# A change to a kernel

A Trainium2 kernel in raw Bass for eight cores. Each change is traced through the code before it is run; then its result is given, and at the end why.

## The inputs

The reference program's inputs, by name, type and shape, before any split over the cores:

~~~text
L0_attn_hidden_states: float32 [4, 4096, 1024]
L0_attn_Wqkv_kernel: float32 [1024, 3072]
L0_attn_Wqkv_bias: float32 [3072]
L0_attn_Wo_kernel: float32 [1024, 1024]
L0_attn_Wo_bias: float32 [1024]
L0_attn_rope_cache: float32 [256, 32, 2]
L0_ffn_W_r: float32 [1024, 1024]
L0_ffn_W_k: float32 [1024, 1024]
L0_ffn_W_v: float32 [1024, 1024]
L0_ffn_mu_r: float32 [1024]
L0_ffn_mu_k: float32 [1024]
~~~

## The kernel

This version passes the check below. Parts that the changes do not touch are left out, as marked.

~~~python
import numpy as np
import ml_dtypes
import concourse.bass as bass
import concourse.mybir as mybir
from concourse.bass_utils import run_bass_kernel_spmd
from contextlib import ExitStack
F32 = mybir.dt.float32
F16 = mybir.dt.float16
BF16 = mybir.dt.bfloat16
AF = mybir.ActivationFunctionType
ALU = mybir.AluOpType
AX = mybir.AxisListType
AP = bass.AP
NH, HD, DM = 16, 64, 1024
NT = 18
FIRST, LAST = 2, 17
GROUPS = {1: [[0, 1], [2, 3, 4, 5], [6, 7, 8, 9], [10, 11, 12, 13], [14, 15, 16, 17]],
          3: [[2, 3], [4, 5, 6, 7], [8, 9, 10, 11], [12, 13, 14, 15], [16, 17]]}
BLOCKS = {1: ["k0", "r0", "k1", "v0", "r1", "v1", "k2", "r2", "v2", "k3", "r3", "v3", "k4", "r4", "v4"],
          3: ["k0", "r0", "v0", "k1", "r1", "v1", "k2", "r2", "v2", "k3", "r3", "v3", "k4", "r4", "v4"]}
# ... lines 21 to 27 stand in the diff
        n, kn = 0, {"k": 0, "r": 0, "v": 0}
        for b in BLOCKS[st]:
            kind, g = b[0], int(b[1:])
            subs = range(8) if kind == "k" else [(i, js) for i in range(len(GROUPS[st][g])) for js in range(2)]
            for s in subs:
                order[st, kind, g, s] = n
                kind_no[st, kind, g, s] = kn[kind]
                n += 1
                kn[kind] += 1
        for kind in "krv":
            kind_no[st, kind, "all"] = kn[kind]
    return order, kind_no
UN, UK = units_of_ffn()
ORDER_KIND = {st: [None] * sum(1 for key in UN if key[0] == st) for st in GROUPS}
for _key, _n in UN.items():
    ORDER_KIND[_key[0]][_n] = (_key[1], UK[_key])
LN_LIST = [(1, t) for t in range(NT)] + [(2, t) for t in range(8)] + [(2, "H")] + [(2, t) for t in range(8, NT)]
LN_LIST += [(3, t) for t in range(FIRST, LAST + 1)]
LN = {key: n for n, key in enumerate(LN_LIST)}
PE_TRANSPOSED = 6
def tp_of(key):
# ... lines 49 to 55 stand in the diff
    count, at = [0] * 8, {}
    for ph, t in plan:
        count[slot(ph, t)] += 16
        at[ph, t] = count[slot(ph, t)]
    return at
BY_POOL = [(2, t) for t in range(NT)] + [(3, t) for t in range(FIRST, FIRST + 8)]
LD = slot_counts([(1, t) for t in range(NT)] + [(3, t) for t in range(FIRST + 8, LAST + 1)])
LD.update(slot_counts(BY_POOL))
STO = slot_counts([(1, t) for t in range(NT)] + [(3, t) for t in range(FIRST, LAST + 1)])
STO.update(slot_counts([(2, t) for t in range(FIRST, LAST + 1)]))
# ... lines 66 to 70 left out
def units_of_step(t):
# ... lines 72 to 79 left out
    if 1 <= t - 4 <= LAST:
# ... lines 81 to 84 left out
U2, EA, EO = {}, {}, {}
U2_LIST = []
for _t in range(STEPS):
    for _u in units_of_step(_t):
        if _u is not None:
            key = (_t,) + _u
            U2[key] = len(U2_LIST)
            U2_LIST.append(key)
            if _u[0] in "bo":
                EO[key] = len(EO) + 1
            else:
                EA[key] = len(EA) + 1
def kv_slot(t):
# ... lines 98 to 108 stand in the diff
    wqkvb_d = dt("wqkvb", [1, 3 * DM], F32, kind="ExternalInput").ap()
    bvt_d = dt("bvt", [128, 8], F32, kind="ExternalInput").ap()
    wo_d = dt("wo", [DM, DM], F32, kind="ExternalInput").ap()
    wob_d = dt("wob", [1, DM], F32, kind="ExternalInput").ap()
    wr_d = dt("wr", [DM, DM], F32, kind="ExternalInput").ap()
    wk_d = dt("wk", [DM, DM], F32, kind="ExternalInput").ap()
    wv_d = dt("wv", [DM, DM], F32, kind="ExternalInput").ap()
    mu_d = dt("mu", [128, 16], F32, kind="ExternalInput").ap()
    cs_d = dt("cs", [128, 2, 3, 64], F32, kind="ExternalInput").ap()
    ident_d = dt("identx", [128, 128], F16, kind="ExternalInput").ap()
    gates_d = dt("gates", [128, 3, 256], BF16, kind="ExternalInput").ap()
    bsel_d = dt("bsel", [128, 1], F32, kind="ExternalInput").ap()
# ... lines 121 to 130 stand in the diff
    gates_sb = sb("gates_sb", [128, 3, 256], BF16)
    mu_sb = sb("mu_sb", [128, 16], F32)
    negmu = sb("negmu", [128, 16], F32)
    bsel_sb = sb("bsel_sb", [128, 1], F32)
# ... lines 135 to 140 stand in the diff
    kq = sb("kq", [128, NT + 1, 2], F32)
    cb = sb("cb", [128, NT], F32)
    cbt = sb("cbt", [128, 2], F32)
    nrm = sb("nrm", [128, NH], F32)
# ... lines 145 to 162 stand in the diff
    with ExitStack() as s2:
        for n, s, d in ATT_TILES:
            att[n] = s2.enter_context(nc.sbuf_tensor(n, s, d))
    pj = st.enter_context(nc.psum_tensor("pj", [128, 2, 512], F32))
    pv = st.enter_context(nc.psum_tensor("pv", [128, 2, 512], F32))
    sc = st.enter_context(nc.psum_tensor("sc", [128, 2, 1024], F32))
    def bank(st_, n):
        b = (n + (2 if st_ == 3 else 0)) % 8
        if b < 2:
            return pj[:, b, :]
# ... lines 173 to 179 stand in the diff
        names += [f"{n}_{stg}" for n in ("pc", "mxk", "mxr", "mk", "mr", "mv", "ek", "er", "sq", "ev", "rd")]
    names += ["mu", "ea", "eo", "kb", "qb", "rk", "rq", "sqk", "sqq", "one", "kn", "qn", "nw", "nr", "kq", "cb", "zero",
# ... lines 182 to 198 stand in the diff
            s = n % 4
            g.wait_ge(S["stt"], n + 1)
# ... lines 201 to 224 stand in the diff
        for gr in (2, 3, 4):
# ... lines 226 to 237 stand in the diff
            g.wait_ge(S[sto_sem(1, t)], STO[1, t])
            load(2, t)
        for t in range(2):
            rstd(LN[2, t])
# ... lines 242 to 251 stand in the diff
            g.wait_ge(S[sto_sem(1, t)], STO[1, t])
            load(2, t)
        def stabiliser(i):
            a, b, c = window(i)
            g.wait_ge(S["kq"], i + 2)
            step(g.tensor_scalar(cbt[:, 0:1], kq[:, a, 0:1], kq[:, b, 0:1], kq[:, c, 0:1], ALU.max, ALU.max))
            g.wait_ge(S["pl"], own[0])
            step(g.tensor_tensor(cbt[:, 1:2], cbt[:, 0:1], kq[:, i + 1, 1:2], ALU.mult))
            g.wait_ge(S["pl"], own[0])
# ... lines 261 to 271 stand in the diff
            if FIRST <= t - 5 <= LAST:
                j = t - 5
                g.wait_ge(S["eo"], EO[t - 1, "o", 1])
# ... lines 275 to 281 stand in the diff
            if t == 18:
                for u in (2, 3):
                    rstd(LN[3, u])
            if t == 19:
                for u in (4, 5):
                    rstd(LN[3, u])
            if 1 <= t - 2 <= LAST:
                stabiliser(t - 2)
            if 10 <= t + 3 < NT:
                g.wait_ge(S[sto_sem(2, t - 5)], STO[2, t - 5])
                load(2, t + 3)
            if t >= 15:
                g.wait_ge(S[sto_sem(2, t - 5)], STO[2, t - 5])
                g.wait_ge(S[sto_sem(2, t - 13)], STO[2, t - 13])
                load(3, t - 13)
            if t == 6:
# ... lines 298 to 314 stand in the diff
        g.wait_ge(S[sto_sem(2, 9)], STO[2, 9])
# ... lines 316 to 324 stand in the diff
            src = x0_d if ph == 1 else xscr
            y.dma_start(xtile(ph, t), src[t * 128:(t + 1) * 128, :]).then_inc(S[ld_sem(ph, t)], 16)
        def ffn_transpose(stg, t):
            p = next(i for i, pr in enumerate(PAIRS[stg]) if t in pr[1])
            o = 16 + 128 * PAIRS[stg][p][1].index(t)
            y.wait_ge(S["ap"], LN[stg, t] + 1)
            if p >= 2:
                y.wait_ge(S[f"mxr_{stg}"], p - 1)
                y.wait_ge(S[f"pc_{stg}"], p)
            y.dma_start(lnf[:, p % 2, :, o:o + 128], ln_tm[:, LN[stg, t] % 2, :], transpose=True
                        ).then_inc(S[tp_of((stg, t))[0]], 16)
        def ffn_store(stg, t):
            g = next(i for i, tl in enumerate(GROUPS[stg]) if t in tl)
            y.wait_ge(S[f"rd_{stg}"], UK[stg, "v", g, (GROUPS[stg][g].index(t), 1)] + 1)
            dst = xscr[t * 128:(t + 1) * 128, :] if stg == 1 else out_d[(t - FIRST) * 128:(t - FIRST + 1) * 128, :]
            y.dma_start(dst, xtile(stg, t)).then_inc(S[sto_sem(stg, t)], 16)
# ... lines 341 to 345 left out
        def ffn_sync(stg):
            for g in range(len(GROUPS[stg])):
                for t in GROUPS[stg][g]:
                    ffn_store(stg, t)
                for t in GROUPS[stg][g]:
                    if t + 8 <= LAST:
# ... lines 352 to 355 left out
                if stg == 1 and g == 3:
                    for t in range(2):
                        y.wait_ge(S["ap"], LN[2, t] + 1)
                        if t == 0:
                            y.wait_ge(S["mxr_1"], len(PAIRS[1]))
                        y.dma_start(att["ln2fm"][:, t % 2, :, :], ln_tm[:, LN[2, t] % 2, :], transpose=True
                                    ).then_inc(S[tp_of((2, t))[0]], 16)
        ffn_sync(1)
        for t in range(STEPS):
            if 1 <= t <= NT + 1:
# ... lines 366 to 368 left out
                y.dma_start(nall[:, :, :], AP(nscr.tensor, 256 * (t - 1), [[0, 128], [2, 128], [1, 2]])
                            ).then_inc(S["nr"], 16)
            if t >= 1 and t + 1 < NT:
                y.wait_ge(S["ap"], LN[2, t + 1] + 1)
                y.wait_ge(S["mu"], U2[t - 1, "v", 1] + 1)
                y.dma_start(att["ln2fm"][:, (t + 1) % 2, :, :], ln_tm[:, LN[2, t + 1] % 2, :], transpose=True
                            ).then_inc(S[tp_of((2, t + 1))[0]], 16)
# ... lines 376 to 384 stand in the diff
                if t >= 5:
                    y.wait_ge(S["score"], 8 * (t - 4))
                if t == 0:
                    y.wait_ge(S["mu"], 1)
                y.dma_start(att["kT"][:, kv_slot(t), :, :], att["krot"][:, :], transpose=True).then_inc(S["tk"], 16)
            if 1 <= t < NT:
                y.wait_ge(S["rq"], t)
                if t >= 5:
                    y.wait_ge(S["score"], 8 * (t - 4))
                y.dma_start(att["qT"][:, t % 4, :, :], att["qrot"][:, :], transpose=True).then_inc(S["tq"], 16)
            if t <= NT:
                y.wait_ge(S["kn"], min(t + 1, NT))
                if t >= 2:
                    y.wait_ge(S["qn"], t - 1)
                y.dma_start(nscr[t:t + 1, :].rearrange("a (p b) -> (a p) b", b=2), knq[:, t, :]
# ... lines 400 to 407 stand in the diff
                        y.wait_ge(S["tk"], 16 * NT)
                        y.wait_ge(S["tq"], 16 * (NT - 1))
                        y.wait_ge(S["mu"], U2[LAST, "v", 1] + 1)
                    ffn_transpose(3, u)
        for t in (6, 7):
            ffn_transpose(3, t)
        ffn_sync(3)
        for t in range(LAST - 7, LAST + 1):
            y.wait_ge(S[sto_sem(3, t)], STO[3, t])
    def transposed(a, t):
        p = t // 2
        a.wait_ge(S["tpe"], t + 1)
# ... lines 420 to 422 left out
        a.activation(lnf[:, p % 2, :, 16 + 128 * (t % 2):144 + 128 * (t % 2)],
                     sc[:, t % 2, :].rearrange("p (c n) -> p c n", c=8), AF.Copy).then_inc(S["tev"], 1)
    def ffn_act(a, stg):
        for b in BLOCKS[stg]:
            kind, g = b[0], int(b[1:])
# ... lines 428 to 431 left out
            if stg == 1 and b == "r0":
                for t in range(4, PE_TRANSPOSED):
                    transposed(a, t)
            if kind == "k":
                kf = kfb[g % 2]
                for j in range(8):
# ... lines 438 to 442 left out
                    a.activation(kf[:, j, 0:n], bank(stg, UN[stg, "k", g, j])[:, 0:n], AF.Relu
# ... lines 444 to 447 left out
                                     ).then_inc(S[f"sq_{stg}"], 1)
                a.wait_ge(S[f"ek_{stg}"], UK[stg, "k", g, 7] + 1)
                a.activation(kf[:, 6:8, 0:n], kf[:, 6:8, 0:n], AF.Square).then_inc(S[f"sq_{stg}"], 1)
            elif kind == "r":
                for i in range(len(GROUPS[stg][g])):
                    for js in range(2):
                        a.wait_ge(S[f"mr_{stg}"], UK[stg, "r", g, (i, js)] + 1)
# ... lines 455 to 461 stand in the diff
            a.dma_start(xtile(1, t), x0_d[t * 128:(t + 1) * 128, :]).then_inc(S[ld_sem(1, t)], 16)
        load(0)
        load(1)
        a.dma_start(ident[:, :], ident_d).then_inc(S["idn"], 16)
        load(2)
        load(3)
        for o, i in ((mu_sb[:, :], mu_d), (bsel_sb[:, :], bsel_d), (gates_sb[:, :, :], gates_d)):
            a.dma_start(o, i).then_inc(S["cst"], 16)
        a.dma_start(t_sb[:, 0, 0:384], cs_d.rearrange("p a b d -> p (a b d)")).then_inc(S["cst"], 16)
        for t in range(4, 8):
            load(t)
        ffn_act(a, 1)
        for t in range(STEPS):
            i = t - 3
            for n in range(8):
                if 1 <= i <= LAST:
                    p = 8 * (i - 1) + n
# ... lines 479 to 487 stand in the diff
                u = un[n] if n < len(un) else None
                if u is not None and u[0] in "kqv":
                    name, js = u
                    key = (t, name, js)
                    src = pj[:, U2[key] % 2, :]
                    a.wait_ge(S["mu"], U2[key] + 1)
                    if name == "k":
# ... lines 495 to 497 left out
                        dst = att["k_tm"][:, 512 * js:512 * (js + 1)]
                    elif name == "q":
# ... lines 500 to 502 left out
                        dst = att["q_tm"][:, 512 * js:512 * (js + 1)]
                    else:
                        if t == 0:
                            a.wait_ge(S["zero"], 1)
                        if t >= 5:
                            a.wait_ge(S["pvd"], 8 * (t - 4))
                        dst = AP(att["vaug"], kv_slot(t) * NH * 65 + 65 * 8 * js, [[6 * NH * 65, 128], [65, 8], [1, 64]])
                    a.activation(dst, src, AF.Copy).then_inc(S["ea"], 1)
                if n == 3 and t < NT:
# ... lines 512 to 514 left out
                    a.activation(att["sqn"][:, :], att["k_tm"][:, :], AF.Square).then_inc(S["sqk"], 1)
                if n == 5 and 1 <= t < NT:
                    a.wait_ge(S["qb"], t)
                    a.wait_ge(S["kn"], t + 1)
                    a.activation(att["sqn"][:, :], att["q_tm"][:, :], AF.Square).then_inc(S["sqq"], 1)
# ... lines 520 to 524 left out
    def stats(v, key):
        n = LN[key]
        ph, t = key
        if t == "H":
# ... lines 529 to 537 left out
    def apply(v, key):
        n = LN[key]
        x = xtile(2, 1) if key[1] == "H" else xtile(*key)
        v.wait_ge(S["rs"], n + 1)
        if n >= 2:
            sem, val = tp_of(LN_LIST[n - 2])
            v.wait_ge(S[sem], val)
        v.tensor_scalar(ln_tm[:, n % 2, :], x, mv[:, n % 4, 0:1], mv[:, n % 4, 3:4], ALU.subtract, ALU.mult
                        ).then_inc(S["ap"], 1)
    def mix_delta(v, stg, p):
        g, tl, o = PAIRS[stg][p]
        b = p % 2
        col = AP(lnf, b * 8 * 272 + 15, [[2 * 8 * 272, 128], [272, 8], [1, 1]])
        end = AP(lnf, (1 - b) * 8 * 272 + 271, [[2 * 8 * 272, 128], [272, 8], [1, 1]])
        for t in tl:
            sem, val = tp_of((stg, t))
            v.wait_ge(S[sem], val)
        if stg == 1 and p == 0:
            v.memset(col, 0.0).then_inc(S["pc_1"], 1)
        elif stg == 3 and p == 0:
            v.wait_ge(S["hc"], 1)
            v.tensor_copy(col, AP(hcol, 0, [[8, 128], [1, 8], [1, 1]])).then_inc(S["pc_3"], 1)
        elif tl[0] == FIRST:
            v.wait_ge(S["cst"], 64)
            v.tensor_scalar(col, end, bsel_sb[:, 0:1], None, ALU.mult).then_inc(S[f"pc_{stg}"], 1)
        else:
            v.tensor_copy(col, end).then_inc(S[f"pc_{stg}"], 1)
        v.wait_ge(S[f"pc_{stg}"], p + 1)
        step(v.tensor_tensor(d_fm[:, :, :], lnf[:, b, :, 16:272], lnf[:, b, :, 15:271], ALU.subtract))
# ... lines 567 to 573 stand in the diff
            if g >= 2:
                last = 7 if which == "k" else (len(GROUPS[stg][g - 2]) - 1, 1)
                v.wait_ge(S[f"m{which}_{stg}"], UK[stg, which, g - 2, last] + 1)
        for c in range(lo, hi):
            inst = v.scalar_tensor_tensor(dst[:, c, o:o + 256], d_fm[:, c, :], negmu[:, moff + c:moff + c + 1],
                                          lnf[:, b, c, 16:272], ALU.mult, ALU.add)
        if hi == 8:
            inst.then_inc(S[f"mx{which}_{stg}"], 1)
# ... lines 582 to 590 left out
    def v_block(v, stg, g):
        n = len(GROUPS[stg][g])
        def residual(i, js):
            u = UK[stg, "v", g, (i, js)]
            x = xtile(stg, GROUPS[stg][g][i])[:, 512 * js:512 * (js + 1)]
            v.wait_ge(S[f"ev_{stg}"], u + 1)
            v.scalar_tensor_tensor(x, t_sb[:, u % 2, :], 0.25, x, ALU.mult, ALU.add).then_inc(S[f"rd_{stg}"], 1)
        before = None
        for i in range(n):
            for js in range(2):
                u = UK[stg, "v", g, (i, js)]
                v.wait_ge(S[f"er_{stg}"], UK[stg, "r", g, (i, js)] + 1)
# ... lines 603 to 609 stand in the diff
                    residual(*before)
                before = (i, js)
        residual(*before)
    def ffn_groups(v, stg):
        G = GROUPS[stg]
        for g in range(len(G)):
            v_block(v, stg, g)
# ... lines 617 to 624 left out
    def vector_program(v):
# ... lines 626 to 633 left out
        v.wait_ge(S["cst"], 64)
        step(v.tensor_scalar(negmu[:, :], mu_sb[:, :], 1.0, None, ALU.subtract))
        v.tensor_copy(rt[:, 0, :, :], AP(t_sb, 0, [[1024, 128], [64, 3], [1, 64]]))
        v.tensor_scalar(rt[:, 1, :, 0:32], AP(t_sb, 192, [[1024, 128], [64, 3], [1, 32]]), -1.0, None, ALU.mult)
        step(v.tensor_copy(rt[:, 1, :, 32:64], AP(t_sb, 224, [[1024, 128], [64, 3], [1, 32]])))
        mix(v, 1, 0)
        norm_pair(v, 1, 4, 5)
        mix(v, 1, 1)
        mix(v, 1, 2)
        ffn_groups(v, 1)
        v.wait_ge(S["mr_1"], UK[1, "r", "all"])
        v.wait_ge(S["mk_1"], UK[1, "k", "all"])
        v.memset(att["bo16"][:, :], 0.0)
        v.memset(AP(att["vaug"], 64, [[6 * NH * 65, 128], [65, 6 * NH], [1, 1]]), 1.0).then_inc(S["zero"], 1)
# ... lines 648 to 654 stand in the diff
        def norm(i, r):
            q = 4 * (i - 1) + r
            src = lambda off, w: AP(pv, (q % 2) * 512 + off, [[1024, 128], [65, 4], [1, w]])
            v.wait_ge(S["pvd"], 8 * (i - 1) + 2 * r + 2)
            step(v.tensor_scalar(zs[:, 0, :], src(64, 1), 1e-30, None, ALU.max))
            v.wait_ge(S["dve"], own[0])
            step(v.reciprocal(zs[:, 1, :], zs[:, 0, :]))
# ... lines 662 to 664 left out
            v.tensor_tensor(AP(att["attn_tm"], (i % 2) * DM + 256 * r, [[2 * DM, 128], [64, 4], [1, 64]]), src(0, 64),
                            AP(zs, 4, [[8, 128], [1, 4], [0, 64]]), ALU.mult).then_inc(S["nm"], 1)
        heads = lambda tl, off: AP(tl, off, [[DM, 128], [128, 8], [64, 2], [1, 64]])
        swapped = lambda tl: AP(tl, 32, [[DM, 128], [64, 16], [-32, 2], [1, 32]])
        halves = lambda tl: AP(tl, 0, [[DM, 128], [64, 16], [32, 2], [1, 32]])
        def rope_products(t, src):
            par = 2 if t == 1 else t % 2
            step(v.tensor_tensor(heads(att["t1"], 0), heads(src, 0),
                                 AP(rt, par * 64, [[384, 128], [0, 8], [0, 2], [1, 64]]), ALU.mult))
            step(v.tensor_tensor(halves(att["t2"]), swapped(src),
                                 AP(rt, 192 + par * 64, [[384, 128], [0, 16], [32, 2], [1, 32]]), ALU.mult))
        def k_bias(t):
            v.wait_ge(S["ea"], EA[t, "k", 1])
            if t == 0:
                v.wait_ge(S["gb"], 16)
            v.tensor_tensor(att["k_tm"][:, :], att["k_tm"][:, :], att["bqk"][:, DM:2 * DM], ALU.add
                            ).then_inc(S["kb"], 1)
        def k_rope_a(t):
            v.wait_ge(S["kb"], t + 1)
            rope_products(t, att["k_tm"])
        def k_rope_b(t):
# ... lines 686 to 688 left out
            v.tensor_tensor(att["krot"][:, :], att["t1"][:, :], att["t2"][:, :], ALU.add).then_inc(S["rk"], 1)
        def q_bias(t):
            v.wait_ge(S["ea"], EA[t, "q", 1])
            v.tensor_tensor(att["q_tm"][:, :], att["q_tm"][:, :], att["bqk"][:, 0:DM], ALU.add
                            ).then_inc(S["qb"], 1)
        def q_rope_a(t):
            v.wait_ge(S["qb"], t)
            rope_products(t, att["q_tm"])
        def q_rope_b(t):
# ... lines 698 to 700 left out
            v.tensor_tensor(att["qrot"][:, :], att["t1"][:, :], att["t2"][:, :], ALU.add).then_inc(S["rq"], 1)
        def max_norm(src, dst, sem, ready, val):
            v.wait_ge(S[ready], val)
            step(v.tensor_reduce(nrm[:, :], src[:, :].rearrange("p (h d) -> p h d", h=NH), AX.X, ALU.add))
            v.wait_ge(S["dve"], own[0])
            v.tensor_reduce(dst, nrm[:, :], AX.X, ALU.max).then_inc(S[sem], 1)
        def spread_norms(t):
            v.wait_ge(S["nr"], 16 * (t + 1))
            v.tensor_reduce(kq[:, t, :], nall[:, :, :].rearrange("p k b -> p b k"), AX.X, ALU.max
                            ).then_inc(S["kq"], 1)
        def out_half(t, js):
            h = slice(512 * js, 512 * (js + 1))
# ... lines 713 to 719 stand in the diff
                v.wait_ge(S["mu"], U2[t, "o", js] + 1)
                v.tensor_tensor(x, pj[:, U2[t, "o", js] % 2, :], x, ALU.add).then_inc(S["eo"], 1)
        def attended(i):
# ... lines 723 to 729 stand in the diff
                norm(i - 1, 2)
            if t >= 1 and t + 1 < NT:
                stats(v, (2, t + 1))
            if attended(i):
                gate(i, 1)
            if t >= 1 and t + 1 < NT:
                apply(v, (2, t + 1))
# ... lines 737 to 765 left out
            if t < NT:
                max_norm(att["sqn"], knq[:, t, 0:1], "kn", "sqk", t + 1)
# ... lines 768 to 779 left out
                mix_part(v, 3, 0, "k", 0, 4)
            if t == 20:
                mix_delta(v, 3, 1)
            if attended(i):
                gate(i, 6)
                norm(i, 1)
            if 1 <= t < NT:
# ... lines 787 to 807 stand in the diff
        mix(v, 3, 2)
        ffn_groups(v, 3)
    def transpose(t, i):
        t.wait_ge(S["ap"], i + 1)
        if i == 0:
            t.wait_ge(S["idn"], 16)
        if i >= 2:
            t.wait_ge(S["tev"], i - 1)
        for c in range(8):
            last = t.matmul(sc[:, i % 2, 128 * c:128 * (c + 1)], ln_tm[:, i % 2, 128 * c:128 * (c + 1)], ident[:, :],
# ... lines 818 to 829 stand in the diff
                    transpose(t, i)
            if stg == 1 and b == "r0":
                t.wait_ge(S["ek_1"], 8)
                for i in range(4, PE_TRANSPOSED):
                    transpose(t, i)
            for s in subs:
                u = UN[stg, kind, g, s]
                first = s in (0, (0, 0))
                if kind == "k" and first:
                    t.wait_ge(S[f"mxk_{stg}"], PAIRS_TO[stg][g])
                if kind == "r" and first:
                    t.wait_ge(S[f"mxr_{stg}"], PAIRS_TO[stg][g])
                if kind == "v" and first:
                    t.wait_ge(S[f"sq_{stg}"], 4 * (g + 1))
                if g == 0 and stg == 1 and kind == "k" and s in (0, 4):
                    t.wait_ge(S["wk0" if s == 0 else "wk1"], 16)
                if g == 0 and stg == 1 and kind == "r" and s in ((0, 0), (0, 1)):
# ... lines 847 to 854 stand in the diff
                    t.wait_ge(S["tev"], PE_TRANSPOSED)
                if u >= 8:
                    kind8, no8 = ORDER_KIND[stg][u - 8]
                    t.wait_ge(S[f"e{kind8}_{stg}"], no8 + 1)
                elif stg == 3:
                    t.wait_ge(S["exp"], 8 * LAST)
                    t.wait_ge(S["nm"], 4 * LAST)
                    if u >= 6:
                        t.wait_ge(S["eo"], EO[21, "o", u - 6])
# ... lines 864 to 876 stand in the diff
        ffn_pe(t, 1)
        def scores(i, n):
            p = 8 * (i - 1) + n
            if n == 0:
                t.wait_ge(S["tk"], 16 * min(i + 2, NT))
                t.wait_ge(S["tq"], 16 * i)
            if p >= 2:
                t.wait_ge(S["exp"], p - 1)
            for ci, w in enumerate(window(i)):
                for e in range(2):
                    h = slice(64 * e, 64 * e + 64)
                    last = t.matmul(sc[:, p % 2, 512 * e + 128 * ci:512 * e + 128 * (ci + 1)],
                                    att["kT"][h, kv_slot(w), n, :], att["qT"][h, i % 4, n, :], start=True, stop=True)
            last.then_inc(S["score"], 1)
        def values(i, n):
            p = 8 * (i - 1) + n
            q = p // 2
            t.wait_ge(S["gate"], p + 1)
            if n == 0:
                t.wait_ge(S["ea"], EA[min(i + 1, LAST), "v", 1])
            if n % 2 == 0 and q >= 2:
                t.wait_ge(S["nm"], q - 1)
            for e in range(2):
# ... lines 900 to 906 stand in the diff
        def unit(s, name, js):
# ... lines 908 to 914 stand in the diff
                sem, val = tp_of((2, s))
                t.wait_ge(S[sem], val)
            if name == "b" and js == 0:
                t.wait_ge(S["wo"], 128)
                t.wait_ge(S["gc"], 32)
            if name == "o" and js == 0:
# ... lines 921 to 924 left out
                t.wait_ge(S["ev_1"], UK[1, "v", "all"])
            elif U2_LIST[u - 2][1] in "bo":
                t.wait_ge(S["eo"], EO[U2_LIST[u - 2]])
            else:
                t.wait_ge(S["ea"], EA[U2_LIST[u - 2]])
            ps = pj[:, u % 2, :]
# ... lines 931 to 946 stand in the diff
            un = units_of_step(s)
            for n in range(8):
                if 1 <= s - 3 <= LAST:
                    scores(s - 3, n)
                if n < len(un) and un[n] is not None:
                    unit(s, *un[n])
                p = 8 * (s - 4) + n - 2
                if 0 <= p < 8 * LAST:
# ... lines 955 to 974 left out
def host_prep(inputs):
# ... lines 976 to 978 left out
    wo = np.ascontiguousarray(inputs["L0_attn_Wo_kernel"], dtype=np.float32)
# ... lines 980 to 983 left out
    wv = np.ascontiguousarray(inputs["L0_ffn_W_v"], dtype=np.float32).T.copy()
# ... lines 985 to 992 left out
    mu = np.concatenate([mu_r.reshape(8, 128).T, mu_k.reshape(8, 128).T], axis=1).copy()
# ... lines 994 to 999 left out
    first = np.concatenate([np.zeros_like(gA), gC], axis=1)
    last = np.concatenate([gA, np.zeros_like(gC)], axis=1)
    in_maps = []
    for core in range(8):
        b, h = core // 2, core % 2
        xs = np.zeros((NT * 128, DM), np.float32)
# ... lines 1006 to 1011 left out
        g1 = first if h == 0 else interior
        g2 = interior if h == 0 else last
# ... lines 1014 to 1018 left out
        in_maps.append(dict(
            x0=xs, wqkv=wqkv_p, wqkvb=wqkvb_p, bvt=bvt, wo=wo, wob=wob[None, :].copy(),
            wr=wr, wk=wk, wv=wv, mu=mu, cs=cs, identx=np.eye(128, dtype=np.float16), gates=np.ascontiguousarray(gates), bsel=bsel))
    return in_maps
_NC_CACHE = None
def kernel(**inputs):
# ... lines 1025 to 1029 left out
    out = np.empty((4, 4096, DM), np.float32)
    for core in range(8):
# ... lines 1032 to 1034 left out
~~~

## The check

Each version is built for the chip and then run in the instruction-level simulator with its race detector on. The run must end, and the outputs must be finite and agree with the reference within bounds. A version can fail by a data race, a semaphore race, a deadlock, NaN or inf, wrong values, a read of memory that it has not written, or a refusal by the build. The simulator fills memory that was never written with NaN and refuses most reads of bytes that still belong to an earlier tile.

## Change 1, to the kernel above

~~~diff
--- before.py
+++ after.py
@@ -21,7 +21,6 @@
 PAIRS = {st: [(g, tl[2 * i:2 * i + 2], 256 * i) for g, tl in enumerate(GROUPS[st]) for i in range(len(tl) // 2)]
          for st in GROUPS}
 PAIRS_TO = {st: [sum(1 for p in PAIRS[st] if p[0] <= g) for g in range(len(GROUPS[st]))] for st in GROUPS}
-XPAR = {1: 0, 3: 1}
 def units_of_ffn():
     order, kind_no = {}, {}
     for st in GROUPS:
@@ -49,7 +48,10 @@
     n = LN[key]
     if n < PE_TRANSPOSED:
         return "tev", n + 1
-    return f"tp{n % 2}", 16 * ((n - PE_TRANSPOSED) // 2 + 1)
+    if key == (2, "H"):
+        return "hw", 16
+    before = sum(1 for m in range(PE_TRANSPOSED, n + 1) if m % 2 == n % 2 and LN_LIST[m] != (2, "H"))
+    return f"tp{n % 2}", 16 * before
 def slot(ph, t):
     return t % 8 if ph == 1 else (t + 2) % 8
 def slot_counts(plan):
@@ -98,11 +100,8 @@
     return 5 if t == 1 else t % 5
 def window(i):
     return [0, 1, 2] if i == 1 else [i - 1, i, i + 1 if i < LAST else 1]
-SLOT_R, SLOT_K, SLOT_V, SLOT_Q2, SLOT_K2 = 0, 1, 2, 3, 4
-SLOT_V2, SLOT_O2 = SLOT_K, SLOT_R
-SLOTS = {1: dict(k=SLOT_K, r=SLOT_R, v=SLOT_V), 3: dict(k=SLOT_K2, r=SLOT_Q2, v=SLOT_V)}
 def build_nc():
-    nc = bass.Bass("TRN2", target_bir_lowering=False)
+    nc = bass.Bass("TRN2", target_bir_lowering=False, dynamic_dma_scratch_size=4096)
     dt = nc.dram_tensor
     x0_d = dt("x0", [NT * 128, DM], F32, kind="ExternalInput").ap()
     wqkv_d = dt("wqkv", [DM, 3 * DM], F32, kind="ExternalInput").ap()
@@ -121,10 +120,23 @@
     out_d = dt("out", [16 * 128, DM], F32, kind="ExternalOutput").ap()
     xscr = dt("xscr", [NT * 128, DM], F32).ap()
     nscr = dt("nscr", [NT + 1, 256], F32).ap()
+    hscr = dt("hscr", [1, DM], F16).ap()
     st = ExitStack()
     sb = lambda n, s, d: st.enter_context(nc.sbuf_tensor(n, s, d))
     xs_sb = sb("xs_sb", [128, 8, DM], F32)
-    w_sb = sb("w_sb", [128, 5, 8, DM], F16)
+    wk_sb = sb("wk_sb", [128, 8, DM], F16)
+    wr_sb = sb("wr_sb", [128, 8, DM], F16)
+    wv_sb = sb("wv_sb", [128, 8, DM], F16)
+    def shared(name, others):
+        with ExitStack() as s0:
+            tiles = [s0.enter_context(nc.sbuf_tensor(*o)) for o in others]
+        return [sb(name, [128, 8, DM], F16)] + tiles
+    wo_sb, th1 = shared("wo_sb", [("th1", [128, 4, DM], F32)])
+    wq_sb, th3 = shared("wq_sb", [("th3", [128, 4, DM], F32)])
+    wka_sb, xk30, xr30 = shared("wka_sb", [("xk30", [128, 8, 512], F16), ("xr30", [128, 8, 512], F16)])
+    wva_sb, xk31, xr31 = shared("wva_sb", [("xk31", [128, 8, 512], F16), ("xr31", [128, 8, 512], F16)])
+    FFN_W = dict(k=wk_sb, r=wr_sb, v=wv_sb)
+    ATT_W = dict(q=wq_sb, k=wka_sb, v=wva_sb, o=wo_sb)
     ln_tm = sb("ln_tm", [128, 2, DM], F16)
     ident = sb("ident", [128, 128], F16)
     row0 = sb("row0", [128, 128], F16)
@@ -135,6 +147,7 @@
     bns = sb("bns", [128, 2, 12], F32)
     mv = sb("mv", [128, 4, 4], F32)
     consts = sb("consts", [128, 2], F32)
+    hraw = sb("hraw", [128, 8], F16)
     hcol = sb("hcol", [128, 8], F16)
     knq = sb("knq", [128, NT + 1, 2], F32)
     nall = sb("nall", [128, 128, 2], F32)
@@ -145,18 +158,18 @@
     zs = sb("zs", [128, 2, 4], F32)
     rt = sb("rt", [128, 2, 3, 64], F16)
     ffn, att = {}, {}
-    FFN_TILES = [("lnf", [128, 2, 8, 272], F16), ("d_fm", [128, 8, 256], F16),
-                 ("xk1", [128, 8, 512], F16), ("xr1", [128, 8, 512], F16),
-                 ("kf1", [128, 8, 512], F16), ("xk0", [128, 8, 512], F16), ("xr0", [128, 8, 512], F16),
-                 ("kf0", [128, 8, 512], F16), ("th", [128, 4, DM], F32), ("t_sb", [128, 2, 512], F32)]
+    FFN_TILES = [("lnf", [128, 2, 8, 272], F16), ("d_fm", [128, 8, 256], F16), ("t_sb", [128, 2, 512], F32),
+                 ("kf0", [128, 8, 512], F16), ("kf1", [128, 8, 512], F16),
+                 ("xk0", [128, 8, 512], F16), ("xr0", [128, 8, 512], F16),
+                 ("xk1", [128, 8, 512], F16), ("xr1", [128, 8, 512], F16)]
     ATT_TILES = [("ln2fm", [128, 2, 8, 128], F16), ("k_tm", [128, DM], F16), ("q_tm", [128, DM], F16),
-                 ("krot", [128, DM], F16), ("qrot", [128, DM], F16), ("padB", [128, DM], F16), ("t1", [128, DM], F16),
+                 ("krot", [128, DM], F16), ("qrot", [128, DM], F16), ("t1", [128, DM], F16),
                  ("t2", [128, DM], F16), ("sqn", [128, DM], BF16),
-                 ("bqk", [128, 2 * DM], F16), ("hfm", [128, 8, 128], F16), ("padA", [128, 1280], F16),
+                 ("bqk", [128, 2 * DM], F16),
                  ("kT", [128, 6, 8, 128], F16), ("vaug", [128, 6, NH * 65], F16),
-                 ("qT", [128, 4, 8, 128], F16), ("padC", [128, 4096], F16), ("probs", [128, 4, 768], BF16),
-                 ("attn_tm", [128, 2, DM], F16), ("attnfm", [128, 2, 8, 128], F16),
-                 ("bo_in", [1, DM], F16), ("bvt_sb", [128, 8], F16), ("bo16", [128, DM], F16)]
+                 ("qT", [128, 4, 8, 128], F16), ("probs", [128, 3, 768], BF16),
+                 ("attn_tm", [128, 2, DM], F16), ("attnfm", [128, 8, 128], F16),
+                 ("bvt_sb", [128, 8], F16), ("bo16", [128, DM], F16)]
     with ExitStack() as s1:
         for n, s, d in FFN_TILES:
             ffn[n] = s1.enter_context(nc.sbuf_tensor(n, s, d))
@@ -173,7 +186,7 @@
         if b < 4:
             return pv[:, b - 2, :]
         return sc[:, (b - 4) // 2, 512 * (b % 2):512 * (b % 2) + 512]
-    names = ["cst", "idn", "wk0", "wk1", "wr0", "wr1", "wv", "wq", "wka", "wva", "wo", "w3k", "w3r", "gb", "gc", "tpe", "tev",
+    names = ["cst", "idn", "wk0", "wk1", "wr0", "wr1", "wv", "wq", "wka", "wva", "wo", "hw", "hr", "gb", "gc", "tpe", "tev",
              "tp0", "tp1", "stt", "rs", "ap", "dve", "pl", "pre", "hc"]
     names += [f"{n}{i}" for n in ("ld", "sto", "ldg", "stg") for i in range(8)]
     for stg in (1, 3):
@@ -182,17 +195,19 @@
               "tk", "tq", "ta", "score", "exp", "gate", "pvd", "nm"]
     S = {n: st.enter_context(nc.semaphore(n)) for n in names}
     xtile = lambda ph, t: xs_sb[:, slot(ph, t), :]
-    xkb = [ffn["xk0"], ffn["xk1"]]
-    xrb = [ffn["xr0"], ffn["xr1"]]
+    xkb = {1: [ffn["xk0"], ffn["xk1"]], 3: [xk30, xk31]}
+    xrb = {1: [ffn["xr0"], ffn["xr1"]], 3: [xr30, xr31]}
+    thb = {1: th1, 3: th3}
     kfb = [ffn["kf0"], ffn["kf1"]]
-    lnf, d_fm, th, t_sb = ffn["lnf"], ffn["d_fm"], ffn["th"], ffn["t_sb"]
+    lnf, d_fm, t_sb = ffn["lnf"], ffn["d_fm"], ffn["t_sb"]
+    bo_in = att["attn_tm"][0:1, 0, :]
     def gpsimd_program(g):
         own = [0]
         def step(inst):
             own[0] += 1
             return inst.then_inc(S["pl"], 1)
-        def weights(sl, src, cols, sem, lo=0, n=DM):
-            g.dma_start(w_sb[:, sl, :, lo:lo + n],
+        def weights(dst, src, cols, sem, lo=0, n=DM):
+            g.dma_start(dst[:, :, lo:lo + n],
                         AP(src.tensor, cols + lo, [[src.shape[1], 128], [128 * src.shape[1], 8], [1, n]])
                         ).then_inc(S[sem], 16)
         def rstd(n):
@@ -201,24 +216,24 @@
             step(g.tensor_scalar(mv[:, s, 2:3], mv[:, s, 1:2], 1e-5, None, ALU.add))
             g.wait_ge(S["pl"], own[0])
             g.tensor_tensor(mv[:, s, 3:4], mv[:, s, 2:3], consts[:, 0:1], ALU.pow).then_inc(S["rs"], 1)
-        def chunk(sl, src, cols, c, sem):
-            g.dma_start(w_sb[:, sl, c, :], AP(src.tensor, c * 128 * src.shape[1] + cols, [[src.shape[1], 128], [1, DM]])
+        def chunk(dst, src, cols, c, sem):
+            g.dma_start(dst[:, c, :], AP(src.tensor, c * 128 * src.shape[1] + cols, [[src.shape[1], 128], [1, DM]])
                         ).then_inc(S[sem], 16)
         def load(ph, t):
             src = xscr[t * 128:(t + 1) * 128, :]
             g.dma_start(xtile(ph, t), src).then_inc(S[ld_sem(ph, t)], 16)
         g.wait_ge(S["ld0"], 16)
         g.wait_ge(S["ld1"], 16)
-        weights(SLOT_K, wk_d, 0, "wk0", 0, 512)
+        weights(wk_sb, wk_d, 0, "wk0", 0, 512)
         g.wait_ge(S["pre"], 1)
         for n in range(2):
             rstd(n)
-        weights(SLOT_K, wk_d, 0, "wk1", 512, 512)
-        weights(SLOT_R, wr_d, 0, "wr0", 0, 512)
-        weights(SLOT_R, wr_d, 0, "wr1", 512, 512)
+        weights(wk_sb, wk_d, 0, "wk1", 512, 512)
         for n in range(2, 4):
             rstd(n)
-        weights(SLOT_V, wv_d, 0, "wv")
+        weights(wr_sb, wr_d, 0, "wr0", 0, 512)
+        weights(wr_sb, wr_d, 0, "wr1", 512, 512)
+        weights(wv_sb, wv_d, 0, "wv")
         for n in range(4, 6):
             rstd(n)
         done = 0
@@ -226,12 +241,14 @@
             for t in GROUPS[1][gr]:
                 rstd(LN[1, t])
             g.wait_ge(S["pc_1"], PAIRS_TO[1][gr])
-            upto = {2: 5, 3: 10, 4: 16}[gr]
+            upto = {2: 8, 3: 16, 4: 24}[gr]
             for c in range(done, upto):
                 if c < 8:
-                    chunk(SLOT_K2, wqkv_d, DM, c, "wka")
+                    chunk(wka_sb, wqkv_d, DM, c, "wka")
+                elif c < 16:
+                    chunk(wva_sb, wqkv_d, 2 * DM, c - 8, "wva")
                 else:
-                    chunk(SLOT_Q2, wqkv_d, 0, c - 8, "wq")
+                    chunk(wq_sb, wqkv_d, 0, c - 16, "wq")
             done = upto
         for t in range(4):
             g.wait_ge(S[sto_sem(1, t + 10)], STO[1, t + 10])
@@ -242,10 +259,9 @@
         g.wait_ge(S["mxr_1"], len(PAIRS[1]))
         g.dma_start(att["bqk"][:, :], AP(wqkvb_d.tensor, 0, [[0, 128], [1, 2 * DM]])).then_inc(S["gb"], 16)
         g.wait_ge(S["mk_1"], UK[1, "k", "all"])
-        weights(SLOT_V2, wqkv_d, 2 * DM, "wva")
         g.wait_ge(S["mr_1"], UK[1, "r", "all"])
         g.wait_ge(S["rd_1"], UK[1, "v", "all"])
-        g.dma_start(att["bo_in"][:, :], wob_d).then_inc(S["gc"], 16)
+        g.dma_start(bo_in, wob_d).then_inc(S["gc"], 16)
         g.dma_start(att["bvt_sb"][:, :], bvt_d).then_inc(S["gc"], 16)
         for t in range(4, 8):
             g.wait_ge(S[sto_sem(1, t + 10)], STO[1, t + 10])
@@ -261,11 +277,6 @@
             step(g.tensor_tensor(cbt[:, 0:1], cbt[:, 1:2], consts[:, 1:2], ALU.pow))
             g.wait_ge(S["pl"], own[0])
             g.tensor_scalar(cb[:, i:i + 1], cbt[:, 0:1], -0.125, None, ALU.mult).then_inc(S["cb"], 1)
-        def w3_chunk(c):
-            if c < 8:
-                chunk(SLOT_K2, wk_d, 0, c, "w3k")
-            else:
-                chunk(SLOT_Q2, wr_d, 0, c - 8, "w3r")
         for t in range(STEPS):
             if t >= 1 and t + 1 < NT:
                 rstd(LN[2, t + 1])
@@ -275,7 +286,7 @@
                 g.dma_start(xscr[j * 128:(j + 1) * 128, :], xtile(2, j)).then_inc(S[sto_sem(2, j)], 16)
             if t < 4:
                 for c in (2 * t, 2 * t + 1):
-                    chunk(SLOT_O2, wo_d, 0, c, "wo")
+                    chunk(wo_sb, wo_d, 0, c, "wo")
             if t == 4:
                 g.wait_ge(S["ap"], LN[2, 0] + 1)
                 load(2, 8)
@@ -298,17 +309,6 @@
                 rstd(LN[2, "H"])
                 g.wait_ge(S["ap"], LN[2, "H"] + 1)
                 load(2, 9)
-            if t == LAST:
-                g.wait_ge(S["mu"], U2[LAST, "q", 1] + 1)
-                for c in range(2):
-                    w3_chunk(c)
-            if t in (18, 19, 20):
-                for m in range(4):
-                    g.wait_ge(S["score"], 8 * (t - 4) + 2 * m + 2)
-                    w3_chunk(2 + 4 * (t - 18) + m)
-            if t == 21:
-                for c in (14, 15):
-                    w3_chunk(c)
         g.wait_ge(S["eo"], EO[21, "o", 1])
         g.dma_start(xscr[LAST * 128:(LAST + 1) * 128, :], xtile(2, LAST)).then_inc(S[sto_sem(2, LAST)], 16)
         g.wait_ge(S[sto_sem(2, LAST)], STO[2, LAST])
@@ -316,9 +316,9 @@
         load(3, 9)
         for u in range(6, LAST + 1):
             rstd(LN[3, u])
-        for sn in ("wk0", "wk1", "wr0", "wr1", "wv", "wva"):
+        for sn in ("wk0", "wk1", "wr0", "wr1", "wv"):
             g.wait_ge(S[sn], 16)
-        for sn in ("wq", "wka", "wo", "w3k", "w3r"):
+        for sn in ("wq", "wka", "wva", "wo"):
             g.wait_ge(S[sn], 128)
     def sync_program(y):
         def load(ph, t):
@@ -376,9 +376,9 @@
             if 1 <= t - 4 <= LAST:
                 i = t - 4
                 y.wait_ge(S["nm"], 4 * i)
-                if i >= 3:
-                    y.wait_ge(S["mu"], U2[i + 2, "o", 1] + 1)
-                y.dma_start(att["attnfm"][:, i % 2, :, :], att["attn_tm"][:, i % 2, :], transpose=True
+                if i >= 2:
+                    y.wait_ge(S["mu"], U2[i + 3, "o", 1] + 1)
+                y.dma_start(att["attnfm"][:, :, :], att["attn_tm"][:, i % 2, :], transpose=True
                             ).then_inc(S["ta"], 16)
             if t < NT:
                 y.wait_ge(S["rk"], t + 1)
@@ -400,8 +400,11 @@
                             ).then_inc(S["nw"], 16)
             if t == 6:
                 y.wait_ge(S["ap"], LN[2, "H"] + 1)
-                y.dma_start(att["hfm"][:, :, :], ln_tm[:, LN[2, "H"] % 2, :], transpose=True
-                            ).then_inc(S[tp_of((2, "H"))[0]], 16)
+                y.dma_start(hscr, ln_tm[127:128, LN[2, "H"] % 2, :]).then_inc(S["hw"], 16)
+            if t == 7:
+                y.wait_ge(S["hw"], 16)
+                y.dma_start(hraw[:, :], AP(hscr.tensor, 0, [[1, 128], [128, 8]]), allow_slow_non_contiguous=True
+                            ).then_inc(S["hr"], 16)
             if t in (18, 19):
                 for u in ((2, 3) if t == 18 else (4, 5)):
                     if u == 2:
@@ -455,7 +458,7 @@
                         if g >= 1 and i == 0 and js == 0:
                             m = len(GROUPS[stg][g - 1]) - 1
                             a.wait_ge(S[f"ev_{stg}"], UK[stg, "v", g - 1, (m, 1)] + 1)
-                        a.activation(th[:, i, 512 * js:512 * (js + 1)], bank(stg, UN[stg, "r", g, (i, js)]),
+                        a.activation(thb[stg][:, i, 512 * js:512 * (js + 1)], bank(stg, UN[stg, "r", g, (i, js)]),
                                      AF.Tanh, scale=0.5).then_inc(S[f"er_{stg}"], 1)
     def scalar_program(a):
         def load(t):
@@ -479,9 +482,9 @@
                     a.wait_ge(S["score"], p + 1)
                     if n == 0:
                         a.wait_ge(S["cb"], i)
-                    if p >= 4:
-                        a.wait_ge(S["pvd"], p - 3)
-                    a.activation(att["probs"][:, p % 4, :].rearrange("p (e k) -> p e k", e=2),
+                    if p >= 3:
+                        a.wait_ge(S["pvd"], p - 2)
+                    a.activation(att["probs"][:, p % 3, :].rearrange("p (e k) -> p e k", e=2),
                                  AP(sc, (p % 2) * 1024, [[2048, 128], [512, 2], [1, 384]]), AF.Exp,
                                  bias=cb[:, i:i + 1], scale=0.125).then_inc(S["exp"], 1)
                 un = units_of_step(t)
@@ -567,7 +570,7 @@
     def mix_part(v, stg, p, which, lo, hi):
         g, tl, o = PAIRS[stg][p]
         b = p % 2
-        dst = (xkb if which == "k" else xrb)[(g + XPAR[stg]) % 2]
+        dst = (xkb if which == "k" else xrb)[stg][g % 2]
         moff = 8 if which == "k" else 0
         if lo == 0:
             v.wait_ge(S["dve"], own[0])
@@ -603,7 +606,7 @@
                 v.wait_ge(S[f"mv_{stg}"], u + 1)
                 if u >= 2:
                     v.wait_ge(S[f"rd_{stg}"], u - 1)
-                v.scalar_tensor_tensor(t_sb[:, u % 2, :], th[:, i, 512 * js:512 * (js + 1)], 1.0,
+                v.scalar_tensor_tensor(t_sb[:, u % 2, :], thb[stg][:, i, 512 * js:512 * (js + 1)], 1.0,
                                        bank(stg, UN[stg, "v", g, (i, js)]), ALU.add, ALU.mult
                                        ).then_inc(S[f"ev_{stg}"], 1)
                 if before is not None:
@@ -648,7 +651,7 @@
         def gate(i, n):
             p = 8 * (i - 1) + n
             gi = 1 if i == FIRST else (2 if i == LAST else 0)
-            edge = AP(att["probs"], (p % 4) * 768, [[4 * 768, 128], [256, 2], [384, 2], [1, 128]])
+            edge = AP(att["probs"], (p % 3) * 768, [[3 * 768, 128], [256, 2], [384, 2], [1, 128]])
             msk = AP(gates_sb, gi * 256, [[768, 128], [128, 2], [0, 2], [1, 128]])
             v.wait_ge(S["exp"], p + 1)
             v.tensor_tensor(edge, edge, msk, ALU.mult).then_inc(S["gate"], 1)
@@ -713,7 +716,7 @@
             if t == 4:
                 v.wait_ge(S["gc"], 32)
                 v.wait_ge(S["mu"], U2[t, "b", js] + 1)
-                v.tensor_tensor(att["bo16"][0:1, h], pj[0:1, U2[t, "b", js] % 2, :], att["bo_in"][:, h], ALU.add
+                v.tensor_tensor(att["bo16"][0:1, h], pj[0:1, U2[t, "b", js] % 2, :], bo_in[:, h], ALU.add
                                 ).then_inc(S["eo"], 1)
             elif 1 <= t - 4 <= LAST:
                 x = xtile(2, t - 4)[:, h]
@@ -723,7 +726,6 @@
             return 1 <= i <= LAST
         for t in range(STEPS):
             i = t - 3
-            out_half(t - 1, 1)
             if attended(i):
                 gate(i, 0)
             if attended(i - 1):
@@ -787,21 +789,20 @@
                 q_rope_b(t)
             if t == 19:
                 mix_part(v, 3, 0, "k", 4, 8)
+            out_half(t, 0)
             if attended(i):
                 gate(i, 7)
             if 1 <= t < NT:
                 max_norm(att["sqn"], knq[:, t + 1, 1:2], "qn", "sqq", t)
-            out_half(t, 0)
+            out_half(t, 1)
             if t == 6:
                 stats(v, (2, "H"))
                 apply(v, (2, "H"))
-            if t == 7:
-                sem, val = tp_of((2, "H"))
-                v.wait_ge(S[sem], val)
+            if t == 9:
+                v.wait_ge(S["hr"], 16)
                 v.tensor_scalar(AP(hcol, 0, [[8, 128], [1, 8], [1, 1]]),
-                                AP(att["hfm"], 127, [[8 * 128, 128], [128, 8], [1, 1]]),
+                                AP(hraw, 0, [[8, 128], [1, 8], [1, 1]]),
                                 bsel_sb[:, 0:1], None, ALU.mult).then_inc(S["hc"], 1)
-        out_half(21, 1)
         mix_part(v, 3, 1, "k", 0, 8)
         norm_pair(v, 3, 6, 7)
         mix_part(v, 3, 1, "r", 0, 8)
@@ -818,12 +819,10 @@
                             start=True, stop=True)
         last.then_inc(S["tpe"], 1)
     def ffn_pe(t, stg):
-        W = SLOTS[stg]
         for b in BLOCKS[stg]:
             kind, g = b[0], int(b[1:])
             tl = GROUPS[stg][g]
             n = 128 * len(tl)
-            xp = (g + XPAR[stg]) % 2
             subs = range(8) if kind == "k" else [(i, js) for i in range(len(tl)) for js in range(2)]
             if stg == 1 and b == "k0":
                 for i in range(4):
@@ -847,8 +846,6 @@
                     t.wait_ge(S["wr0" if s == (0, 0) else "wr1"], 16)
                 if g == 0 and stg == 1 and kind == "v" and first:
                     t.wait_ge(S["wv"], 16)
-                if g == 0 and stg == 3 and kind in "kr" and first:
-                    t.wait_ge(S["w3k" if kind == "k" else "w3r"], 128)
                 if stg == 1 and 4 <= u < 8:
                     t.wait_ge(S["tev"], 4)
                 if stg == 1 and 12 <= u < 16:
@@ -864,13 +861,13 @@
                 ps = bank(stg, u)
                 for c in range(8):
                     if kind == "k":
-                        last = t.matmul(ps[:, 0:n], w_sb[:, W["k"], c, 128 * s:128 * (s + 1)], xkb[xp][:, c, 0:n],
+                        last = t.matmul(ps[:, 0:n], wk_sb[:, c, 128 * s:128 * (s + 1)], xkb[stg][g % 2][:, c, 0:n],
                                         start=(c == 0), stop=(c == 7))
                     else:
                         i, js = s
-                        src = xrb[xp] if kind == "r" else kfb[g % 2]
+                        src = xrb[stg][g % 2] if kind == "r" else kfb[g % 2]
                         last = t.matmul(ps, src[:, c, 128 * i:128 * (i + 1)],
-                                        w_sb[:, W[kind], c, 512 * js:512 * (js + 1)],
+                                        FFN_W[kind][:, c, 512 * js:512 * (js + 1)],
                                         start=(c == 0), stop=(c == 7))
                 last.then_inc(S[f"m{kind}_{stg}"], 1)
     def tensor_program(t):
@@ -900,7 +897,7 @@
                 h = 2 * n + e
                 for ci, w in enumerate(window(i)):
                     last = t.matmul(pv[:, q % 2, 65 * (h % 4):65 * (h % 4) + 65],
-                                    att["probs"][:, p % 4, 384 * e + 128 * ci:384 * e + 128 * (ci + 1)],
+                                    att["probs"][:, p % 3, 384 * e + 128 * ci:384 * e + 128 * (ci + 1)],
                                     att["vaug"][:, kv_slot(w), 65 * h:65 * h + 65],
                                     start=(ci == 0), stop=(ci == 2))
             last.then_inc(S["pvd"], 1)
@@ -908,7 +905,7 @@
             key = (s, name, js)
             u = U2[key]
             if s == 0 and js == 0:
-                t.wait_ge(S["wka" if name == "k" else "wva"], 128 if name == "k" else 16)
+                t.wait_ge(S["wka" if name == "k" else "wva"], 128)
             if s == 1 and name == "q" and js == 0:
                 t.wait_ge(S["wq"], 128)
             if name == "k" and js == 0:
@@ -931,16 +928,15 @@
             for c in range(8):
                 cols = slice(512 * js, 512 * (js + 1))
                 if name == "b":
-                    last = t.matmul(ps[0:1, :], att["bvt_sb"][:, c:c + 1], w_sb[:, SLOT_O2, c, cols],
+                    last = t.matmul(ps[0:1, :], att["bvt_sb"][:, c:c + 1], wo_sb[:, c, cols],
                                     start=(c == 0), stop=(c == 7))
                 elif name == "o":
                     if c == 0:
                         t.matmul(ps, row0[:, :], att["bo16"][:, cols], start=True, stop=False)
-                    last = t.matmul(ps, att["attnfm"][:, (s - 4) % 2, c, :], w_sb[:, SLOT_O2, c, cols],
+                    last = t.matmul(ps, att["attnfm"][:, c, :], wo_sb[:, c, cols],
                                     start=False, stop=(c == 7))
                 else:
-                    sl = {"k": SLOT_K2, "q": SLOT_Q2, "v": SLOT_V2}[name]
-                    last = t.matmul(ps, att["ln2fm"][:, s % 2, c, :], w_sb[:, sl, c, cols],
+                    last = t.matmul(ps, att["ln2fm"][:, s % 2, c, :], ATT_W[name][:, c, cols],
                                     start=(c == 0), stop=(c == 7))
             last.then_inc(S["mu"], 1)
         for s in range(STEPS):
~~~

### Trace

1. Hunks in order.
- `XPAR` is removed. `tp_of` sends `(2, "H")` to `hw` and leaves it out of the `tp0`/`tp1` counts.
- The slot constants go. The DMA scratch becomes 4096.
- `w_sb` becomes seven weight tiles. `th1` lies over `wo_sb`, `th3` over `wq_sb`, `xk30/xr30` over `wka_sb`, `xk31/xr31` over `wva_sb`. `hscr` and `hraw` are added.
- `FFN_TILES` is reordered. `ATT_TILES` loses its pads, `hfm` and `bo_in`; `probs` has 3 slots and `attnfm` one.
- Semaphores `w3k/w3r` become `hw/hr`. Weight loads are regrouped and the stage 3 reloads disappear.
- The `attnfm` wait changes. The H row goes through DRAM. Exp, gate and values use `p % 3`. `out_half(t, 0)` and `out_half(t, 1)` move. Operand names change in `ffn_pe` and `unit`.

2. Space, per partition.
- Permanent: 32768 (`xs_sb`) + 114688 (seven weights) + 4096 (`ln_tm`) + 512 + 1536 (`gates_sb`) + 2604 (small tiles) = 156204.
- FFN: 8704 + 4096 + 4096 + 16384 + 32768 = 66048.
- ATT: 4096 + 14336 + 4096 + 12288 + 12480 + 8192 + 4608 + 4096 + 2048 + 16 + 2048 = 68304.
- Total 224508. The limit is about 225,100, so about 600 bytes remain. Rounding nine small tiles up to 32 bytes costs under 200. It fits. The Trainium skill's SBUF page gives 224 KiB active less the descriptor scratch. It does not say how small the scratch may be.

3. Weight overlays. `th1` is last read by the `ev_1` instructions. `chunk(wo_sb, ...)` comes after `g.wait_ge(S["rd_1"], UK[1, "v", "all"])`: closed. `th3` is written after `mr_3`, which TensorE raises after every q matmul: closed. `xk30` to `xr31` are written after the stage 3 transposes. The sync queue issues those only after `y.wait_ge(S["mu"], U2[LAST, "v", 1] + 1)`, and `mix_delta` waits on their semaphore. TensorE matmuls complete in program order, so the weights are dead if k and q precede v in `units_of_step`, whose body is left out. The stage 3 reloads are not needed, since `wk_sb`, `wr_sb` and `wv_sb` are never overwritten.

4. H row. `LN[2, "H"]` = 18 + 8 = 26. `ln_tm` slot 0 is reused by number 28, whose `apply` waits for `hw` at 16. Sync waits `hw` before reading `hscr`, so the DRAM read follows the full count. `[[1, 128], [128, 8]]` puts feature 128c + p at `hraw[p, c]`, the layout of column 127 of `hfm`. The vector engine waits `hr` 16 at t = 9. For (2,8), number 27, the odd count is unaffected. For (2,9), number 28, m = 26 is skipped and sync makes no increment for it. The counts agree.

5. `attnfm`, one slot. At t = i + 4 the previous reader is unit `o` of step i + 3, and the wait is `U2[i + 3, "o", 1] + 1` from i = 2. At i = 17 it names step 20, which exists. `bo_in` is row 0 of `attn_tm` slot 0. It is read at t = 4, while `norm(1, r)` writes slot 1 and `norm(2, 0)` first writes slot 0 at t = 5. Its DMA waits on `mr_1`, so `xr1` beneath it is dead. Closed.

6. `probs` with 3 slots. Exp p waits for `pvd` p - 2, so values p - 3 are complete: the right slot. Is there a cycle? Values p - 3 are issued in TensorE iteration p - 1, before scores p. Scores p need exp p - 2. For p = 10: exp 10 needs values 7, issued at iteration 9, whose scores need exp 7. No cycle. `out_half(t, 0)` before gate 7: values 7 are issued two iterations after scores 7, past the `o` units of that step if they are its last two. The unit order is left out, but nothing printed closes a cycle.

7. Stage 3 over attention tiles. New offsets from the common base: `lnf` 0–8704, `d_fm` to 12800, `t_sb` to 16896, `kf0` to 25088, `kf1` to 33280, `xk0` to 41472, `xr0` to 49664, `xk1` to 57856, `xr1` to 66048. `kf0` and `kf1` cover `sqn`, `bqk` and `kT`. Scalar writes them after `mk_3`, and TensorE first waits on `exp` 8·LAST and `nm` 4·LAST. Closed.

8. Attention over stage 1. `ln2fm` is at 0–4096, then `k_tm`, `q_tm`, `krot`, `qrot`, `t1`, `t2`, `sqn` to 18432, `bqk` 18432–22528, `kT` to 34816, `vaug` to 47296. The `vaug` memset lies over `kf1`'s neighbours `xk0` and `xr0` and waits for `mk_1` and `mr_1`. `bvt_sb` and `bo16` start at 66240 and above, past the FFN end. `ln2fm` waits for all of `mxr_1`. These close.

9. Does anything still use the bytes beneath `bqk`? It now lies wholly inside `kf0`, 16896–25088. Group 4 has g % 2 = 0, so block `k4` writes `kf0` by Relu and Square, and `v4` reads it through `kfb[g % 2]`. The `bqk` DMA is preceded by the stores of tiles 10 to 13, `rstd(LN[2, 0])` and `rstd(LN[2, 1])`, and `g.wait_ge(S["mxr_1"], len(PAIRS[1]))`. Tile 13 belongs to group 3. `mxr_1` says only that the mixing is finished, which must precede `r4`. The waits for `mk_1`, `mr_1` and `rd_1` follow the `bqk` DMA on that queue. No explicit wait covers `v4`.

10. Could `rstd(LN[2, 1])` imply the end of `v4`? Only if `stats` of (2,0) and (2,1) come after `v_block(v, 1, 4)` on VectorE. Those vector lines in `ffn_groups` are left out. Printed evidence points the other way: `ffn_sync` waits on `ap` of (2,0) and (2,1) under `g == 3`, before the stores of group 4. The old layout also had `bqk` at 20480–24576, inside `xk1`/`xr1` (12800–29184). Those are group 3 buffers, already dead once tile 13 is stored, and `padA` made `kT` begin exactly where `xr1` ended. An early `bqk` was safe there and is not safe over `kf0`.

11. If the statistics do precede `v_block` 4, the DMA write of `bqk` and the `k4` writes or `v4` reads of `kf0` have no ordering. The race detector would meet that first, before wrong values or bias arise. If they follow it, `mv_1` orders everything and the step closes.

12. Weighing: space, the weight overlays, the H path and the smaller rings close as far as the printed lines go. The riskiest access is the `bqk` load over `kf0`. The only line just ahead of it is the `mxr_1` wait, which does not protect `kf0`, and the hidden placement of two normalisations decides. The forecast is a data race on those SBUF bytes, with moderate confidence.

Verdict before the run: it fails with a data race (chance of passing: 42 in 100).

### Result

The version failed with a data race.

~~~text
RaceCondition: Single-core race (core 0)
WRITE(bqk) without proper synchronization with prior op WRITE(kf0) which is Activation instruction #97, but this WRITE is only synchronized with Activation instructions through #95. The current op is SDMA packets on SWDGE queue 0 (qPoolDynamic) engines 0,1,2,3,4,5,6,7,8,9,10,11,12,13,14,15 (#33 on engine 0).
Prior Instruction I-8145 : ACT Activation out=[dt.float16@kf0_set+512:[[4096, 128], [1, 512]]] in=[dt.float32@pj_set+512:[[1024, 128], [1, 512]], 0, 1, 0] func=ActivationFunctionType.Relu  update:S[ek_1]++1
Current Instruction I-9401 :  PL DMACopy out=[dt.float16@bqk_set:[[2048, 128], [1, 2048]]] in=[dt.float32@wqkvb_set:[[0, 128], [1, 2048]]] queue=qPoolDynamic mode=Copy oob_is_err=True cce_op=AluOpType.bypass single_packet=False ant_dge_precooked=False  update:S[gb]+=16
~~~

## Trying a fix

Step 9 found this fault. `WRITE(bqk)`, Pool instruction I-9401, meets the Relu write of `kf0` at 512, I-8145, Activation #97; the synchronization reaches #95. The load needs the end of `v4`, which the following `rd_1` wait supplies through `ev_1` and `mv_1`.

~~~diff
--- before.py
+++ after.py
@@ -258,8 +258,8 @@
             rstd(LN[2, t])
         g.wait_ge(S["mxr_1"], len(PAIRS[1]))
-        g.dma_start(att["bqk"][:, :], AP(wqkvb_d.tensor, 0, [[0, 128], [1, 2 * DM]])).then_inc(S["gb"], 16)
         g.wait_ge(S["mk_1"], UK[1, "k", "all"])
         g.wait_ge(S["mr_1"], UK[1, "r", "all"])
         g.wait_ge(S["rd_1"], UK[1, "v", "all"])
+        g.dma_start(att["bqk"][:, :], AP(wqkvb_d.tensor, 0, [[0, 128], [1, 2 * DM]])).then_inc(S["gb"], 16)
         g.dma_start(bo_in, wob_d).then_inc(S["gc"], 16)
         g.dma_start(att["bvt_sb"][:, :], bvt_d).then_inc(S["gc"], 16)
~~~

The full `rd_1` count follows every value matmul of stage 1, and these follow the writes of `kf0`. The load then starts over dead bytes. `gb` is first awaited by `k_bias(0)`, after all of `ffn_groups(v, 1)`, so the later issue closes no cycle. No count or space changes. The remaining risk is a second fault, hidden so far, in the H path, the three `probs` slots or the stage 3 overlays. Chance of passing: 85 in 100.

The patched version passed the check.

The run confirms the forecast: with the load behind the `rd_1` wait the check passes, so no further fault in the H path, the rings or the overlays showed; the patched version was not run on a chip. The patch cures the fault. In this layout, with `mv_1` raised only by the last matmul of each unit, no correct place lets the load start before the last `v4` matmul. A full `mv_1` wait just before the load would be the narrower place, untested.

## Why change 1 failed

The rule comes from the code: a write to aliased bytes must be ordered after other engines' earlier uses of those bytes, by a wait on the last user or through other waits, and a wait placed after the load on its queue does not serve. Before the change `bqk` lay at 20480–24576, over the `xk1` tail and `xr1`, last used by group 3. After it, `bqk` lies at 18432–22528, inside `kf0`, which block `k4` writes and `v4` reads. A chip could be harmed too, depending on timing: the Trainium skill's page "Trainium Architecture — The Big Picture" calls unsynchronised concurrent access to the same memory a real hazard.

The trace in hindsight. Steps 9 to 11 decided it, and they hold. Step 10 left the place of the two normalisations open because those lines are left out; the result settles that the waits ahead of the load do not order block `k4`. Step 11 named both the `k4` writes and the `v4` reads; the race was reported on a write. Steps 3 and 6 leaned on the hidden unit order. The patched version keeps those weight overlays and rings and passes in the simulator.

To carry over. When tiles in an overlay are reordered or pads removed, recompute each tile's byte range and check that the waits before its first write cover the last user of the bytes now beneath it, above all for a load issued before the full phase waits.
